# Three graph-attention layers with two top-two mixture-of-experts feed-forward layers

A Trainium2 kernel in raw Bass, and a series of changes to it. Each change is traced through the code, then its result is given.

The 3125 nodes are kept as 25 windows of 125 rows, and the edges are handled as 46 blocks of ten 125-edge tiles. In `edges`, `sp` loads indices, codes and gates, `pool` gathers source rows into `rowbuf`, and `pe`, `act` and `dve` form scores, a running segment maximum, weights and weighted sums, with most buffers doubled by block parity. `experts` ranks the two best experts per node, scatters rows to `xs_tab`, runs blocks of 128 rows through two matmul layers with an activation between them, and gathers the results back. Engines are ordered by counted semaphores; several start with a credit, such as 2 on `s_sc`, so that the first blocks need no special case. Most semaphores belong to a phase, which clears them on `pool` and releases them, while `gather_sem` keeps its semaphores for the whole build.

## The inputs

The reference program's inputs, by name, type and shape:

~~~text
x: float32 [3125, 256]
src: int32 [53125]
dst: int32 [53125]
L0_gnn_W1: float32 [256, 256]
L0_gnn_a1_src: float32 [4, 64]
L0_gnn_a1_dst: float32 [4, 64]
L0_gnn_W2: float32 [256, 256]
L0_gnn_a2_src: float32 [1, 256]
L0_gnn_a2_dst: float32 [1, 256]
L0_ffn_gate_w: float32 [256, 16]
L0_ffn_gate_b: float32 [16]
L0_ffn_w1: float32 [16, 256, 512]
L0_ffn_b1: float32 [16, 512]
L0_ffn_w2: float32 [16, 512, 256]
L0_ffn_b2: float32 [16, 256]
L0_ffn_gamma: float32 [256]
L0_ffn_beta: float32 [256]
L1_gnn_W_qkv: float32 [256, 768]
L1_gnn_b_qkv: float32 [768]
L1_gnn_W_out: float32 [256, 256]
L1_gnn_b_out: float32 [256]
L1_ffn_Wr: float32 [256, 8]
L1_ffn_br: float32 [8]
L1_ffn_ln_g: float32 [8, 256]
L1_ffn_ln_b: float32 [8, 256]
L1_ffn_W1: float32 [8, 256, 1024]
L1_ffn_b1: float32 [8, 1024]
L1_ffn_W2: float32 [8, 1024, 256]
L1_ffn_b2: float32 [8, 256]
~~~

## The kernel

This version passes the check below. Parts that the changes do not touch are left out, as marked.

~~~python
from contextlib import ExitStack, contextmanager
import numpy as np
import concourse.bass as bass
from concourse import mybir
F32 = mybir.dt.float32
I32 = mybir.dt.int32
ALU = mybir.AluOpType
ACT = mybir.ActivationFunctionType
AX = mybir.AxisListType.X
N, D, E = 3125, 256, 53125
W = 125
NW = N // W
NV = NW + 1
NT = E // W
G = 10
NB = 46
NP = NB * G
PC = 4
PQ = NP // PC
HEAD = W
FAR = -3.0e38
MAGIC = 12582912.0
EPS = 1e-5
KC = D // 128
assert NP >= NT + NW - 1 and NB % 2 == 0 and NP % PC == 0 and NV % 2 == 0
FFN = [dict(E=16, F=512), dict(E=8, F=1024)]
for _f in FFN:
    _f["NBLK"] = (2 * N - _f["E"]) // 128 + _f["E"]
    _f["FC"] = _f["F"] // 128
    _f["o2"] = KC * _f["F"]
    _f["ob"] = _f["o2"] + _f["FC"] * D
    _f["og"] = _f["ob"] + _f["FC"]
    _f["PK"] = _f["og"] + 2 * KC
SLOTS = 128 * max(f["NBLK"] for f in FFN)
ATT = [dict(H=4, ROW=260), dict(H=1, ROW=257), dict(H=8, ROW=512)]
def build(nc, t):
    with ExitStack() as top:
        def sb(name, shape, dt=F32, stack=top):
            return stack.enter_context(nc.sbuf_tensor(name, shape, dt))
        sems = [[]]
        def sem(name):
            sems[-1].append(nc.alloc_semaphore(name=name))
            return sems[-1][-1]
        def gather_sem(name):
            return top.enter_context(nc.semaphore(name))
        @contextmanager
        def phase():
# ... lines 48 to 54 left out
                    def _(pool):
                        for s in mine:
                            pool.sem_clear(s)
            for s in mine:
                nc.release_semaphore(s)
        v, a, g = nc.vector, nc.scalar, nc.gpsimd
        gate_tab = nc.dram_tensor("gate_tab", (NP, W + 1), F32).ap()
        code_tab = nc.dram_tensor("code_tab", (NP, W), F32).ap()
        srcs_tab = nc.dram_tensor("srcs_tab", (NB, W, G), I32).ap()
        row_tab = [nc.dram_tensor(f"row_tab{l}", (NV * W, ATT[l]["ROW"]), F32).ap() for l in range(3)]
        head_tab = [nc.dram_tensor(f"head_tab{l}", (NP, D + 2 * ATT[l]["H"]), F32).ap() for l in range(3)]
        xs_tab = nc.dram_tensor("xs_tab", (SLOTS, D), F32).ap()
        ys_tab = nc.dram_tensor("ys_tab", (SLOTS, D), F32).ap()
# ... lines 68 to 88 left out
        with phase() as ph:
            def ps(name, shape):
                return ph.enter_context(nc.psum_tensor(name, shape, F32))
# ... lines 92 to 141 left out
            def _(sp):
                for k in range(2):
                    sp.dma_start(ends_i[0:1, k, :], t["ends"][k:k + 1, :]).then_inc(s_in, 16)
                sp.dma_start(xcur[:, 0:NW, :], t["x"].rearrange("(w p) d -> p w d", p=W)).then_inc(s_in, 16)
                sp.wait_ge(s_zero, 1)
                for k in range(SLOTS * D // (128 * 4096)):
                    sp.dma_start(xs_tab.rearrange("(k p r) d -> k p (r d)", p=128, r=4096 // D)[k],
                                 zero[:]).then_inc(s_out, 16)
                sp.wait_ge(s_rows, 1)
                sp.dma_start(gate_tab.rearrange("(c p) e -> p c e", p=PQ), gate[:]).then_inc(s_out, 16)
                sp.dma_start(code_tab.rearrange("(c p) e -> p c e", p=PQ), dco[:]).then_inc(s_out, 16)
                sp.wait_ge(s_cols, 1)
                sp.dma_start(srcs_tab.rearrange("n p g -> p n g"),
                             srcp[:].rearrange("p (n g) -> p n g", g=G)).then_inc(s_out, 16)
                sp.wait_ge(s_out, 16 * (3 + SLOTS * D // (128 * 4096)))
            @block.gpsimd
            def _(pool):
                g.memset(ones[:], 1.0).then_inc(s_const, 1)
                pool.wait_ge(s_const, 1)
                g.affine_select(out=ident[:], in_=ones[:], compare_op=ALU.is_equal, fill=0.0, base=0,
                                pattern=[[-1, 128]], channel_multiplier=1).then_inc(s_const, 1)
                g.iota(iota_row[:], pattern=[[1, 128]], base=0, channel_multiplier=0,
                       allow_small_or_imprecise_dtypes=True).then_inc(s_const, 1)
                g.iota(iota_col[:], pattern=[[1, 1]], base=0, channel_multiplier=1,
                       allow_small_or_imprecise_dtypes=True).then_inc(s_const, 1)
                g.iota(tnum[:], pattern=[[1, NT]], base=0, channel_multiplier=0,
                       allow_small_or_imprecise_dtypes=True).then_inc(s_const, 1)
                g.iota(bnum[:], pattern=[[PQ, PC]], base=0, channel_multiplier=1,
                       allow_small_or_imprecise_dtypes=True).then_inc(s_const, 1)
                pool.wait_ge(s_tb, 1)
                for c in range(PC):
                    g.indirect_dma_start(out=er_i[:, c, :], out_offset=None, in_=t["edges"],
                                         in_offset=bass.IndirectOffsetOnAxis(ap=tb_i[:, c:c + 1], axis=0)
                                         ).then_inc(s_er, 16)
                pool.wait_ge(s_er, 16 * PC)
            @block.tensor
            def _(pe):
                pe.wait_ge(s_const, 6)
                pe.wait_ge(s_stair, 1)
                for k in range(2):
                    last = mm(p_b[:, k, 0:NT], ones[0:1, 0:PQ], stair[0:1, k, :], start=True, stop=True)
                last.then_inc(s_bc, 1)
                pe.wait_ge(s_rows, 1)
                for c in range(PC):
                    for k, (out, src) in enumerate(((p_t[0], mco[:, c, :]), (p_t[1], st[:, c, :]),
                                                    (p_t[2], er[:, c, W + 2:2 * W + 2]))):
                        nc.tensor.transpose(out[:, c * PQ:(c + 1) * PQ], src, ident[0:PQ, 0:PQ])
                    nc.tensor.transpose(p_w[:, c * PQ:(c + 1) * PQ], wb[:, c:c + 1], ident[0:PQ, 0:PQ])
                    last = mm(p_h[:, c * PQ:(c + 1) * PQ], hdst[:, c:c + 1].to_broadcast([PQ, 8]),
                              ident[0:PQ, 0:PQ], start=True, stop=True)
                last.then_inc(s_tr, 1)
                pe.wait_ge(s_hf, 1)
                for c in range(PC):
                    last = nc.tensor.transpose(p_b[:, 0, c:c + 1], hr2[0:1, c * PQ:(c + 1) * PQ],
                                               ident[0:1, 0:1])
                last.then_inc(s_trd, 1)
            @block.vector
            def _(dve):
# ... lines 200 to 203 left out
                dve.wait_ge(s_in, 48)
                dve.wait_ge(s_const, 6)
                vd(v.tensor_copy(ends[:], ends_i[:]))
                vd(v.tensor_scalar(low[:], ends[:], -(W // 2) * 1.0, 1.0 / W, ALU.add, ALU.mult))
# ... lines 208 to 267 left out
                v.tensor_copy(hfirst[:], p_b[:, 0, 0:PC])
        def norm_stats(dve, src, s_var, s_std):
            with dve.Fori(0, NV) as w:
                v.bn_stats(stats[:, bass.ds(w, 1), :].rearrange("p a b -> p (a b)"),
# ... lines 272 to 280 left out
            v.tensor_tensor(lt[0][:], lt[0][:], lt[1][:], ALU.add)
            v.drain().then_inc(s_var, 1)
            dve.wait_ge(s_std, 1)
            vd(v.reciprocal(rstd[:], lt[2][:]))
        def norm_apply(dve, src, dst):
# ... lines 286 to 290 left out
            v.drain()
        def norm_sqrt(act, s_var, s_std):
            act.wait_ge(s_var, 1)
            a.activation(lt[2][:], lt[0][:], ACT.Sqrt).then_inc(s_std, 1)
        def sem2(name):
            return [sem(f"{name}{k}") for k in range(2)]
        def project(name, src, cols, loads, wt, emit, norm=False, dve_first=None, pe_first=None,
                    rows=None, row_dram=None, frees=None):
            nb = (cols + 511) // 512
            with phase() as ph:
                slot = sb(name + "slot", [W, 2, D], F32, ph)
                tr = sb(name + "tr", [128, 2, KC, 128], F32, ph)
                p_tr = [ph.enter_context(nc.psum_tensor(f"{name}p_tr{k}", [128, 512], F32)) for k in range(2)]
                p_o = [ph.enter_context(nc.psum_tensor(f"{name}p_o{k}", [128, 512 * nb], F32)) for k in range(2)]
# ... lines 305 to 313 left out
                def _(sp):
                    for dst, dram in loads:
                        sp.dma_start(dst, dram, allow_slow_non_contiguous=True).then_inc(s_load, 16)
                    if rows is not None:
                        for k in range(2):
                            sp.sem_inc(s_row[k], 16)
                        with sp.Fori(0, NV // 2) as i:
                            for k in range(2):
                                sp.wait_ge(s_emit, i * 2 + k + 3)
                                sp.dma_start(row_dram[bass.ds(i * (2 * W) + k * W, W), :],
                                             rows[k][:]).then_inc(s_row[k], 16)
                        for k in range(2):
                            sp.wait_ge(s_row[k], 16 * (NV // 2 + 1))
                    sp.wait_ge(s_load, 16 * len(loads))
                @block.scalar
                def _(act):
                    act.sem_inc(s_feat, 2)
                    if norm:
                        norm_sqrt(act, s_var, s_std)
                    with act.Fori(0, NV // 2) as i:
                        for k in range(2):
                            act.wait_ge(s_turn, i * 2 + k + 3)
                            act.wait_ge(s_prod, i * 2 + k + 1)
                            a.activation(tr[:, k, :, 0:W],
                                         p_tr[k][:, 0:256].rearrange("p (c w) -> p c w", c=KC)[:, :, 0:W],
                                         ACT.Copy).then_inc(s_feat, 1)
# ... lines 340 to 396 left out
        def edges(l, acc, scale):
            H, RW, dots = ATT[l]["H"], D + 2 * ATT[l]["H"], l == 2
            V0 = D if dots else 0
            GW = V0 + RW
            GH = G * H
            name = f"e{l}_"
            with phase() as ph:
                rowbuf = [sb(f"{name}rowbuf{k}", [W, G, GW], F32, ph) for k in range(2)]
                idx = [sb(f"{name}idx{k}", [W, G], I32, ph) for k in range(2)]
                codet = [sb(f"{name}codet{k}", [W, G * W], F32, ph) for k in range(2)]
                gates = [sb(f"{name}gates{k}", [GH, W + 1], F32, ph) for k in range(2)]
                hot = [sb(f"{name}hot{k}", [W, G, W + 1], F32, ph) for k in range(2)]
                zb = [sb(f"{name}zb{k}", [W + 1, G, RW], F32, ph) for k in range(2)]
                prod = sb(f"{name}prod", [W, 3, 2 * D], F32, ph) if dots else sb(f"{name}prod", [W, GH], F32, ph)
                sc = sb(f"{name}sc", [W, GH], F32, ph)
                df = sb(f"{name}df", [W, GH], F32, ph)
                fw = sb(f"{name}fw", [GH, W], F32, ph)
                mx = sb(f"{name}mx", [GH, W], F32, ph)
                p_q = [ph.enter_context(nc.psum_tensor(f"{name}p_q{k}", [W, 512], F32)) for k in range(2)]
                p_z = [ph.enter_context(nc.psum_tensor(f"{name}p_z{k}", [W + 1, 512], F32)) for k in range(2)]
                p_sc = ph.enter_context(nc.psum_tensor(f"{name}p_sc", [GH, 512], F32))
                p_m = ph.enter_context(nc.psum_tensor(f"{name}p_m", [W, 512], F32))
                s_ld = sem2(name + "ld")
                s_go = sem(name + "go")
                s_seen = sem(name + "seen")
                s_rows = [gather_sem(f"{name}rows{k}") for k in range(2)]
                s_codet = sem(name + "codet")
                s_hot = sem(name + "hot")
                s_q = sem(name + "q")
                s_mul = sem(name + "mul")
                s_red = sem(name + "red")
                s_sc = sem(name + "sc")
                s_tsc = sem(name + "tsc")
                s_fw = sem(name + "fw")
                s_mx = sem(name + "mx")
                s_tm = sem(name + "tm")
                s_df = sem(name + "df")
                s_w = sem(name + "w")
                s_wv = sem(name + "wv")
                s_z = sem(name + "z")
                s_zb = sem(name + "zb")
                s_acc = sem(name + "acc")
                s_hs = sem2(name + "hs")
                block = ph.enter_context(nc.Block())
                NG = G // 2
                def dmas(n, par, each):
                    return n * (each // 2) + (each - par * (each // 2))
                @block.sync
                def _(sp):
                    with sp.Fori(0, NB // 2) as i:
                        for par in range(2):
                            n = i * 2 + par
                            sp.wait_ge(s_mx, n + 1)
                            sp.dma_start(idx[par][:], srcs_tab[bass.ds(n, 1)].rearrange("a p g -> (a p) g")
                                         ).then_inc(s_ld[par], 16)
                            sp.dma_start(codet[par][:],
                                         code_tab[bass.ds(n * G, G), :].rearrange("(o g) e -> o (g e)", o=1)
                                         .to_broadcast([W, G * W])).then_inc(s_ld[par], 16)
                            sp.dma_start(gates[par][:],
                                         gate_tab[bass.ds(n * G, G), :].unsqueeze(1)
                                         .to_broadcast([G, H, W + 1])).then_inc(s_ld[par], 16)
                    for par in range(2):
                        sp.wait_ge(s_ld[par], 48 * (NB // 2))
                @block.gpsimd
                def _(pool):
                    with pool.Fori(0, NB // 2) as i:
                        for par in range(2):
                            n = i * 2 + par
                            pool.wait_ge(s_ld[par], dmas(n, par, 48))
                            pool.wait_ge(s_z, n * G + G)
                            pool.sem_inc(s_go, 1)
                            for q in range(G):
                                g.indirect_dma_start(
                                    out=rowbuf[par][:, q, 0:ATT[l]["ROW"]], out_offset=None, in_=row_tab[l],
                                    in_offset=bass.IndirectOffsetOnAxis(ap=idx[par][:, q:q + 1], axis=0)
                                ).then_inc(s_rows[par], 16)
# ... lines 473 to 495 left out
                def _(pe):
                    pe.sem_inc(s_z, 2 * G)
                    with pe.Fori(0, NB // 2) as i:
                        for par in range(2):
# ... lines 500 to 503 left out
                            if dots:
                                for q in range(NG):
                                    pe.wait_ge(s_mul, n * NG + (q + 1))
                                    for r in range(2):
                                        last = mm(p_q[(par * NG + q) % 2][:, r * D:(r + 1) * D],
# ... lines 509 to 512 left out
                            else:
                                pe.wait_ge(s_sc, n + 1)
                                for q in range(G):
                                    last = mm(p_q[par][:, q * H:(q + 1) * H], codet[par][:, q * W:(q + 1) * W],
                                              dwin[:, bass.ds(wins[q], 1), 0:H].rearrange("p a b -> p (a b)"),
                                              start=True, stop=True)
                                last.then_inc(s_q, 1)
                            pe.wait_ge(s_sc, n + 3)
                            pe.sem_inc(s_seen, 1)
                            nc.tensor.transpose(p_sc[:, 0:W], sc[:], ident[0:W, 0:W]).then_inc(s_tsc, 1)
                            pe.wait_ge(s_mx, n + 3)
                            pe.sem_inc(s_seen, 1)
                            nc.tensor.transpose(p_m[:, 0:GH], mx[:], ident[0:GH, 0:GH]).then_inc(s_tm, 1)
                            pe.wait_ge(s_hot, n + 1)
                            pe.wait_ge(s_wv, n + 1)
# ... lines 528 to 532 left out
                def _(dve):
                    v.memset(acc[:], 0.0).then_inc(s_acc, 2 * G)
                    dve.sem_inc(s_mul, 2)
                    dve.sem_inc(s_sc, 2)
                    dve.sem_inc(s_mx, 2)
                    def add_up(n, par, pairs):
                        for q in pairs:
                            w = dve.value_load(wtab[0:1, bass.ds(n * G + q, 1)], min_val=0, max_val=NW)
                            into = acc[:, bass.ds(w, 1), :].rearrange("p a b -> p (a b)")
                            dve.wait_ge(s_zb, n * G + (q + 3))
                            dve.wait_ge(s_acc, n * G + (q + 2 * G))
                            v.tensor_tensor(into, into, zb[par][:, q, :], ALU.add).then_inc(s_acc, 1)
                    def scores(n, par):
                        dve.wait_ge(s_ld[par], dmas(n, par, 48))
                        v.tensor_scalar(codet[par][:], codet[par][:], iota_col[0:W, :], None,
                                        ALU.is_equal).then_inc(s_codet, 1)
                        v.tensor_tensor(hot[par][:], iota_row[0:W, 0:W + 1].unsqueeze(1).to_broadcast([W, G, W + 1]),
                                        mcode[:, bass.ds(n * G, G)].unsqueeze(2).to_broadcast([W, G, W + 1]),
                                        ALU.is_equal).then_inc(s_hot, 1)
                        dve.wait_ge(s_rows[par], dmas(n, par, 16 * G))
                        if dots:
                            def multiply(q):
                                if q >= 3:
                                    dve.wait_ge(s_red, n * NG + (q - 2))
                                dve.wait_ge(s_q, n * NG + (q + 1))
                                v.tensor_tensor(prod[:, q % 3, :].rearrange("p (r d) -> p r d", r=2),
                                                rowbuf[par][:, 2 * q:2 * q + 2, 0:D],
                                                p_q[(par * NG + q) % 2][:].rearrange("p (r d) -> p r d", r=2),
                                                ALU.mult).then_inc(s_mul, 1)
                            multiply(0)
                            for q in range(NG):
                                if q + 1 < NG:
                                    multiply(q + 1)
                                dve.wait_ge(s_mul, n * NG + (q + 3))
                                v.tensor_reduce(sc[:, 2 * H * q:2 * H * (q + 1)],
                                                       prod[:, q % 3, :].rearrange("p (h d) -> p h d", d=D // H),
                                                       AX, ALU.add).then_inc(s_red, 1)
                            dve.wait_ge(s_red, n * NG + NG)
                            dve.sem_inc(s_sc, 1)
                        else:
                            dve.wait_ge(s_q, n + 1)
                            v.tensor_tensor(prod[:].rearrange("p (g h) -> p g h", h=H),
                                            rowbuf[par][:, :, D:D + H],
                                            p_q[par][:, 0:GH].rearrange("p (g h) -> p g h", h=H),
                                            ALU.add).then_inc(s_mul, 1)
                            dve.wait_ge(s_mul, n + 3)
                            v.scalar_tensor_tensor(out=sc[:], in0=prod[:], scalar=0.2, in1=prod[:],
                                                   op0=ALU.mult, op1=ALU.max).then_inc(s_sc, 1)
                    def weights(n, par, between):
                        between(0)
                        dve.wait_ge(s_tsc, n + 1)
                        v.tensor_tensor_scan(out=fw[:], data0=gates[par][:, 0:W], data1=p_sc[:, 0:W], initial=FAR,
                                             op0=ALU.add, op1=ALU.max).then_inc(s_fw, 1)
                        between(1)
# ... lines 587 to 591 left out
                        dve.wait_ge(s_tm, n + 1)
                        v.tensor_tensor(df[:], sc[:], p_m[:, 0:GH], ALU.subtract).then_inc(s_df, 1)
                        v.tensor_tensor(rowbuf[par][:, :, V0 + D + H:V0 + RW],
                                        p_m[:, 0:GH].rearrange("p (g h) -> p g h", h=H),
                                        first[:, bass.ds(n * G, G)].unsqueeze(2).to_broadcast([W, G, H]), ALU.mult)
                        between(3)
# ... lines 598 to 612 left out
        def merge(l, acc, scale, finish):
            H, RW = ATT[l]["H"], D + 2 * ATT[l]["H"]
            name = f"m{l}_"
            with phase() as ph:
# ... lines 617 to 626 left out
                p_r = ph.enter_context(nc.psum_tensor(name + "p_r", [8, 512], F32))
                p_c = ph.enter_context(nc.psum_tensor(name + "p_c", [PQ, 512], F32))
                p_w = [ph.enter_context(nc.psum_tensor(f"{name}p_w{k}", [W, 512], F32)) for k in range(2)]
# ... lines 630 to 637 left out
                def _(sp):
                    sp.dma_start(hrows[:], head_tab[l].rearrange("(c p) r -> p c r", p=PQ)).then_inc(s_in, 16)
                    sp.wait_ge(s_in, 16)
                @block.gpsimd
                def _(pool):
                    g.iota(winof[:], pattern=[[W, NV]], base=0, channel_multiplier=0,
                           allow_small_or_imprecise_dtypes=True).then_inc(s_iota, 1)
# ... lines 645 to 667 left out
                def _(act):
                    act.sem_inc(s_ev, 2)
                    act.wait_ge(s_hx, 1)
                    a.activation(hr[:], hx[:], ACT.Exp, scale=scale).then_inc(s_hr, 1)
                    with act.Fori(0, NV // 2) as i:
                        for k in range(2):
                            act.wait_ge(s_p, i * 2 + k + 3)
                            a.activation(acc2[:, bass.ds(i * 2 + k, 1), :].rearrange("p a b -> p (a b)"),
                                         p_w[k][:, 0:RW], ACT.Copy).then_inc(s_ev, 1)
                    act.wait_ge(s_sh, 1)
                    a.activation(sm[0][:], sm[0][:], ACT.Exp, scale=scale)
                    a.activation(sm[1][:], sm[1][:], ACT.Exp, scale=scale).then_inc(s_ex, 1)
# ... lines 680 to 740 left out
        def experts(f, last_layer):
            cf = FFN[f]
            NE, FC, NBLK = cf["E"], cf["FC"], cf["NBLK"]
            name = f"x{f}_"
            with ExitStack() as keep:
                logit = sb(name + "logit", [W, NV, NE], F32, keep)
                wt2 = [sb(f"{name}wt{k}", [W, NW], F32, keep) for k in range(2)]
                pos = [sb(f"{name}pos{k}", [W, NW], I32, keep) for k in range(2)]
                bexp = sb(name + "bexp", [1, NBLK], I32, keep)
                with phase() as ph:
# ... lines 751 to 757 left out
                with phase() as ph:
                    def arr(n, shape=(W, NW, NE)):
                        return sb(name + n, list(shape), F32, ph)
                    lg = logit[:, 0:NW, :]
                    order = arr("order", (W, NE))
                    eq, key, lg2, both, base, rank = [arr(n) for n in ("eq", "key", "lg2", "both", "base", "rank")]
                    oh = [arr("oh0"), arr("oh1")]
                    top1, top2, kmax, dd, ee = [arr(n, (W, NW)) for n in ("top1", "top2", "kmax", "dd", "ee")]
                    colt, reset, run = [arr(n, (W, NE, NW)) for n in ("colt", "reset", "run")]
                    steps = arr("steps", (W, NW))
                    nblk, cend, zer = [arr(n, (W, NE)) for n in ("nblk", "cend", "zer")]
                    lower = arr("lower", (W, W))
                    bnum = arr("bnum", (1, NBLK))
                    bcmp = arr("bcmp", (1, NBLK, NE))
                    bsum = arr("bsum", (1, NBLK))
                    p_rank = ph.enter_context(nc.psum_tensor(name + "p_rank", [W, 512], F32))
                    p_col = ph.enter_context(nc.psum_tensor(name + "p_col", [W, 512], F32))
                    s_const, s_both, s_ranks, s_dd, s_ee, s_pos, s_var, s_std = [
                        sem(name + n) for n in ("const", "both", "ranks", "dd", "ee", "pos", "var", "std")]
                    s_sent = gather_sem(name + "sent")
                    block = ph.enter_context(nc.Block())
                    @block.gpsimd
                    def _(pool):
                        g.iota(order[:], pattern=[[-1, NE]], base=NE, channel_multiplier=0,
                               allow_small_or_imprecise_dtypes=True).then_inc(s_const, 1)
                        g.iota(steps[:], pattern=[[128, NW]], base=0, channel_multiplier=0,
                               allow_small_or_imprecise_dtypes=True).then_inc(s_const, 1)
                        g.iota(bnum[:], pattern=[[1, NBLK]], base=0, channel_multiplier=0,
                               allow_small_or_imprecise_dtypes=True).then_inc(s_const, 1)
                        g.affine_select(out=lower[:], in_=ones[0:W, 0:W], compare_op=ALU.is_ge, fill=0.0, base=-1,
                                        pattern=[[1, W]], channel_multiplier=-1).then_inc(s_const, 1)
                        pool.wait_ge(s_pos, 1)
                        for w in range(NW):
                            for k in range(2):
                                g.indirect_dma_start(out=xs_tab, in_=z[:, w, :], in_offset=None,
                                                     out_offset=bass.IndirectOffsetOnAxis(ap=pos[k][:, w:w + 1], axis=0)
                                                     ).then_inc(s_sent, 16)
                        pool.wait_ge(s_sent, 16 * 2 * NW)
                    @block.tensor
                    def _(pe):
                        pe.wait_ge(s_both, 1)
                        flat = both[:].rearrange("p w e -> p (w e)")
                        mm(p_rank[:, 0:NW * NE], lower[:], flat, start=True, stop=True)
                        mm(p_col[:, 0:NW * NE], ones[0:W, 0:W], flat, start=True, stop=True).then_inc(s_ranks, 1)
                    @block.scalar
                    def _(act):
                        act.wait_ge(s_dd, 1)
                        a.activation(ee[:], dd[:], ACT.Exp).then_inc(s_ee, 1)
                        if f == 1:
                            norm_sqrt(act, s_var, s_std)
                    @block.vector
                    def _(dve):
                        def wide(ap):
                            return ap.unsqueeze(2).to_broadcast([W, NW, NE])
                        def each(ap):
                            return ap.unsqueeze(1).to_broadcast([W, NW, NE])
                        dve.wait_ge(s_const, 4)
                        def pick(src, best, hot):
                            vd(v.tensor_reduce(best[:], src, AX, ALU.max))
# ... lines 817 to 825 left out
                        v.tensor_tensor(dd[:], top2[:], top1[:], ALU.subtract)
                        v.drain().then_inc(s_both, 1)
                        dve.sem_inc(s_dd, 1)
                        dve.wait_ge(s_ee, 1)
                        vd(v.tensor_scalar(dd[:], ee[:], 1.0, None, ALU.add))
                        vd(v.reciprocal(wt2[0][:], dd[:]))
                        v.tensor_tensor(wt2[1][:], ee[:], wt2[0][:], ALU.mult)
                        v.memset(reset[:], 1.0)
                        dve.wait_ge(s_ranks, 1)
                        v.tensor_copy(colt[:], p_col[:, 0:NW * NE].rearrange("p (w e) -> p e w", e=NE))
                        v.memset(zer[:], 0.0)
# ... lines 837 to 855 left out
                        for k in range(2):
                            vd(v.tensor_tensor(key[:], rank[:], oh[k][:], ALU.mult))
                            vd(v.tensor_reduce(top1[:], key[:], AX, ALU.add))
                            vd(v.tensor_copy(pos[k][:], top1[:]))
                        vd(v.tensor_tensor(bcmp[:], cend[0:1, :].unsqueeze(1).to_broadcast([1, NBLK, NE]),
                                           bnum[:].unsqueeze(2).to_broadcast([1, NBLK, NE]), ALU.is_le))
                        vd(v.tensor_reduce(bsum[:], bcmp[:], AX, ALU.add))
                        vd(v.tensor_scalar(bexp[:], bsum[:], NE - 1.0, None, ALU.min))
                        if f == 1:
                            norm_stats(dve, z, s_var, s_std)
                            norm_apply(dve, z, z)
                        v.drain().then_inc(s_pos, 1)
                with phase() as ph:
                    pack = [sb(f"{name}pack{k}", [128, cf["PK"]], F32, ph) for k in range(2)]
                    b2 = [sb(f"{name}b2{k}", [1, D], F32, ph) for k in range(2)]
                    xb = [sb(f"{name}xb{k}", [128, D], F32, ph) for k in range(2)]
                    xt = [sb(f"{name}xt{k}", [128, KC, 128], F32, ph) for k in range(2)]
                    ht = [sb(f"{name}ht{k}", [128, FC, 128], F32, ph) for k in range(2)]
                    yb = [sb(f"{name}yb{k}", [128, D], F32, ph) for k in range(2)]
                    p_x = [ph.enter_context(nc.psum_tensor(f"{name}p_x{k}", [128, 512], F32)) for k in range(2)]
                    p_h = [ph.enter_context(nc.psum_tensor(f"{name}p_h{k}", [128, max(4, FC), 128], F32)) for k in range(2)]
                    p_y = [ph.enter_context(nc.psum_tensor(f"{name}p_y{k}", [128, 512], F32))
                           for k in range(2)] if FC == 4 else None
                    if p_y is None:
                        p_y = [ph.enter_context(nc.psum_tensor(f"{name}p_y{k}", [128, 512], F32)) for k in range(2)]
                    s_w = sem2(name + "w")
                    s_xt = sem(name + "xtp")
                    s_xs = sem(name + "xs")
                    s_h = sem(name + "h")
                    s_hs = sem(name + "hs")
                    s_y = sem(name + "y")
                    s_ys = sem(name + "ys")
                    s_st = sem2(name + "st")
                    block = ph.enter_context(nc.Block())
                    @block.sync
                    def _(sp):
                        for k in range(2):
                            sp.sem_inc(s_st[k], 16)
                        def load(b, k):
                            e = sp.value_load(bexp[0:1, bass.ds(b, 1)], min_val=0, max_val=NE - 1)
                            sp.wait_ge(s_y, b + 1)
                            sp.dma_start(xb[k][:], xs_tab[bass.ds(b * 128, 128), :]).then_inc(s_w[k], 16)
                            sp.dma_start(pack[k][:], t[f"pack{f}"][bass.ds(e, 1)].rearrange("a p c -> (a p) c")
                                         ).then_inc(s_w[k], 16)
                            sp.dma_start(b2[k][:], t[f"b2_{f}"][bass.ds(e, 1), :]).then_inc(s_w[k], 16)
                        def store(b, k):
# ... lines 902 to 915 left out
                    def _(pe):
                        pe.sem_inc(s_xt, 2)
                        pe.sem_inc(s_y, 2)
                        def hidden(b, k):
                            pe.wait_ge(s_w[k], b * 24 + (48 - 24 * k))
# ... lines 921 to 924 left out
                            last.then_inc(s_xt, 1)
                            pe.wait_ge(s_hs, b * FC + FC)
                            pe.wait_ge(s_xs, b + 3)
                            for j in range(FC):
                                for c in range(KC):
                                    o = c * cf["F"] + j * 128
                                    last = mm(p_h[k][:, j, :], pack[k][:, o:o + 128], xt[k][:, c, :],
                                              start=c == 0, stop=c == KC - 1)
                                last.then_inc(s_h, 1)
                        def output(b, k):
                            pe.wait_ge(s_ys, b + 1)
                            mm(p_y[k][:, 0:D], ones[0:1, :], b2[k][:], start=True, stop=False)
                            for j in range(FC):
                                pe.wait_ge(s_hs, b * FC + (j + 1 + 2 * FC))
                                o = cf["o2"] + j * D
                                last = mm(p_y[k][:, 0:D], ht[k][:, j, :], pack[k][:, o:o + D],
                                          start=False, stop=j == FC - 1)
                            last.then_inc(s_y, 1)
                        hidden(0, 0)
                        with pe.Fori(0, NBLK // 2 - 1) as i:
                            for k in range(2):
                                hidden(i * 2 + k + 1, 1 - k)
                                output(i * 2 + k, k)
                        hidden(NBLK - 1, 1)
                        output(NBLK - 2, 0)
                        output(NBLK - 1, 1)
                    @block.scalar
                    def _(act):
                        act.sem_inc(s_hs, 2 * FC)
                        with act.Fori(0, NBLK // 2) as i:
                            for k in range(2):
                                act.wait_ge(s_y, i * 2 + k + 1)
                                for j in range(FC):
                                    if j % 4 == 0:
                                        act.wait_ge(s_h, (i * 2 + k) * FC + (j + 4))
                                    a.activation(ht[k][:, j, :], p_h[k][:, j, :], ACT.Relu if f == 0 else ACT.Gelu,
                                                 bias=pack[k][:, cf["ob"] + j:cf["ob"] + j + 1]).then_inc(s_hs, 1)
                    @block.vector
                    def _(dve):
                        dve.sem_inc(s_xs, 2)
                        dve.sem_inc(s_ys, 2)
                        def features(b, k):
                            dve.wait_ge(s_xt, b + 3)
                            if f == 0:
                                v.tensor_copy(xt[k][:].rearrange("p c m -> p (c m)"), p_x[k][:, 0:D]).then_inc(s_xs, 1)
                            else:
                                for c in range(KC):
                                    last = v.tensor_scalar(xt[k][:, c, :], p_x[k][:, c * 128:(c + 1) * 128],
# ... lines 973 to 981 left out
                        with dve.Fori(0, NBLK // 2 - 1) as i:
                            for k in range(2):
                                features(i * 2 + k + 1, 1 - k)
                                result(i * 2 + k, k)
                        features(NBLK - 1, 1)
                        result(NBLK - 2, 0)
                        result(NBLK - 1, 1)
                with phase() as ph:
                    R = 5
                    got = [[sb(f"{name}got{r}_{k}", [W, D], F32, ph) for k in range(2)] for r in range(R)]
                    gb2 = sb(name + "gamma", [W, 2, D], F32, ph)
                    wide = sb(name + "wide", [W, NW, D], F32, ph) if f == 0 else None
                    s_got = [gather_sem(f"{name}got{r}") for r in range(R)]
                    s_used, s_g, s_var, s_std, s_out, s_c = [sem(name + n) for n in ("used", "gam", "var2", "std2", "out", "c")]
                    block = ph.enter_context(nc.Block())
                    @block.gpsimd
                    def _(pool):
                        for w in range(NW):
                            if w >= R:
                                pool.wait_ge(s_used, w - R + 1)
                            for k in range(2):
                                g.indirect_dma_start(out=got[w % R][k][:], out_offset=None, in_=ys_tab,
                                                     in_offset=bass.IndirectOffsetOnAxis(ap=pos[k][:, w:w + 1], axis=0)
                                                     ).then_inc(s_got[w % R], 16)
                    @block.scalar
                    def _(act):
                        if f == 0:
                            norm_sqrt(act, s_var, s_std)
                    @block.vector
                    def _(dve):
                        into = z if f == 0 else xcur
                        c = 0
                        for w in range(NW):
                            dve.wait_ge(s_got[w % R], 32 * (w // R + 1))
                            v.scalar_tensor_tensor(out=into[:, w, :], in0=got[w % R][0][:], scalar=wt2[0][:, w:w + 1],
                                                   in1=into[:, w, :], op0=ALU.mult, op1=ALU.add).then_inc(s_c, 1)
                            dve.wait_ge(s_c, w + 1)
                            v.scalar_tensor_tensor(out=into[:, w, :], in0=got[w % R][1][:], scalar=wt2[1][:, w:w + 1],
                                                   in1=into[:, w, :], op0=ALU.mult, op1=ALU.add).then_inc(s_used, 1)
                        if f == 0:
                            dve.wait_ge(s_g, 32)
                            v.drain()
                            norm_stats(dve, z, s_var, s_std)
                            norm_apply(dve, z, z)
                            vd(v.tensor_tensor(wide[:], z[:, 0:NW, :],
                                               gb2[:, 0:1, :].to_broadcast([W, NW, D]), ALU.mult))
                            v.tensor_tensor(xcur[:, 0:NW, :], xcur[:, 0:NW, :],
                                            gb2[:, 1:2, :].to_broadcast([W, NW, D]), ALU.add)
                            v.drain()
                            v.tensor_tensor(xcur[:, 0:NW, :], xcur[:, 0:NW, :], wide[:], ALU.add)
                    @block.sync
                    def _(sp):
                        if f == 0:
                            for k, n in enumerate(("gamma", "beta")):
                                sp.dma_start(gb2[:, k, :], t[n].to_broadcast([W, D])).then_inc(s_g, 16)
                            sp.wait_ge(s_g, 32)
                        else:
                            sp.wait_ge(s_used, NW)
                            sp.dma_start(t["out"].rearrange("(w p) d -> p w d", p=W), xcur[:, 0:NW, :]).then_inc(s_out, 16)
                            sp.wait_ge(s_out, 16)
        with ExitStack() as gat:
            for l in range(2):
                H, RW = ATT[l]["H"], D + 2 * ATT[l]["H"]
                src = z if l == 0 else None
                with phase() as ph:
# ... lines 1047 to 1050 left out
                    p_a = ph.enter_context(nc.psum_tensor(f"p_a{l}", [128, 512], F32))
# ... lines 1052 to 1064 left out
                        def _(dve):
                            v.memset(amat[:], 0.0)
                            v.drain().then_inc(s_am, 1)
                        @pre.sync
                        def _(sp):
                            sp.wait_ge(s_am, 1)
                            n = 0
                            for k, nm in enumerate(("src", "dst")):
                                for h in range(H):
                                    for o in range(h * (D // H), (h + 1) * (D // H), min(128, D // H)):
                                        m = min(128, D // H)
                                        sp.dma_start(amat[o % 128:o % 128 + m, o // 128, k * H + h:k * H + h + 1],
                                                     t[f"a{l}_{nm}"][o:o + m, :]).then_inc(s_ld2, 16)
                                        n += 1
                            sp.wait_ge(s_ld2, 16 * n)
# ... lines 1080 to 1099 left out
        DH = D // ATT[2]["H"]
# ... lines 1101 to 1111 left out
        with phase() as ph:
            RW = D + 2 * ATT[2]["H"]
# ... lines 1114 to 1137 left out
def kernel(**inputs):
# ... lines 1139 to 1172 left out
    t = {k: nc.dram_tensor("in_" + k, val.shape, mybir.dt.from_np(val.dtype), kind="ExternalInput").ap()
         for k, val in arrays.items()}
    t["out"] = nc.dram_tensor("out_0", (N, D), F32, kind="ExternalOutput").ap()
# ... lines 1176 to 1179 left out
~~~

## The check

Each version is built for the chip and then run in the instruction-level simulator with its race detector on. The run must end, and the outputs must be finite and agree with the reference within bounds. A version can fail by a data race (a PSUM bank conflict among them), a semaphore race, a deadlock, NaN or inf, wrong values, a read of memory that it has not written, or a refusal by the build. The simulator fills memory that was never written with NaN and refuses most reads of bytes that still belong to an earlier tile.

## Change 1, to the kernel above

~~~diff
--- before.py
+++ after.py
@@ -955,8 +955,7 @@
                             for k in range(2):
                                 act.wait_ge(s_y, i * 2 + k + 1)
                                 for j in range(FC):
-                                    if j % 4 == 0:
-                                        act.wait_ge(s_h, (i * 2 + k) * FC + (j + 4))
+                                    act.wait_ge(s_h, (i * 2 + k) * FC + (j + 1))
                                     a.activation(ht[k][:, j, :], p_h[k][:, j, :], ACT.Relu if f == 0 else ACT.Gelu,
                                                  bias=pack[k][:, cf["ob"] + j:cf["ob"] + j + 1]).then_inc(s_hs, 1)
                     @block.vector
@@ -991,7 +990,7 @@
                     got = [[sb(f"{name}got{r}_{k}", [W, D], F32, ph) for k in range(2)] for r in range(R)]
                     gb2 = sb(name + "gamma", [W, 2, D], F32, ph)
                     wide = sb(name + "wide", [W, NW, D], F32, ph) if f == 0 else None
-                    s_got = [gather_sem(f"{name}got{r}") for r in range(R)]
+                    s_got = [sem(f"{name}got{r}") for r in range(R)]
                     s_used, s_g, s_var, s_std, s_out, s_c = [sem(name + n) for n in ("used", "gam", "var2", "std2", "out", "c")]
                     block = ph.enter_context(nc.Block())
                     @block.gpsimd
~~~

The change makes the scalar engine wait on `s_h` before every activation rather than every fourth, and allocates the `s_got` semaphores through `sem` instead of `gather_sem`. Two things are to be checked: whether `p_h[k][:, j, :]` can be read safely while `pe` writes later columns of `p_h[k]`, and whether semaphores that indirect DMAs increment may be cleared and released at the phase's end.

For `f` = 0, `FC` is 512 / 128 = 4, so `p_h[k]` holds 4 × 128 fp32 per partition, 2048 bytes: one PSUM bank for all four j. `pe` fills them in turn with `KC` = 2 matmuls each, and `last.then_inc(s_h, 1)` fires once per j. In block 0 the new wait `(i * 2 + k) * FC + (j + 1)` is 1 for j = 0. `act` then reads `p_h[0][:, 0, :]` with only the first pair of matmuls ordered before it, while `pe` goes on to j = 1, 2 and 3; its waits on `s_hs` and `s_xs` stand ahead of the j loop.

The Trainium skill, page "PSUM — Partial Sum Buffer", forbids two engines in one bank and quadrant at once, disjoint columns included; the chip raises a collision and does not arbitrate. Both sides span 128 partitions, so the read of j = 0 conflicts with the writes of j = 1, 2 and 3.

Each `s_got[r]` receives five windows × 2 × 16 = 160, and `dve` waits up to `32 * (w // R + 1)` = 160, so every increment is awaited. That place does not decide; the shared bank does.

Verdict: it fails with a data race.

Result: the version failed with a data race.

~~~text
PsumBankConflict: PSUM bank conflict (core 0): Activation READ(x0_p_h0) and the earlier PE WRITE(x0_p_h0) both use PSUM bank 2, partitions 0-31, and nothing orders them: the earlier instruction is PE instruction #2606 and engine Activation is only synchronized with PE instructions through #2600. Two engines may not access one 2048-byte PSUM bank within the same 32-partition quadrant at the same time, reads included and whether or not their bytes overlap (here partitions 0-127 on PE and 0-127 on Activation): the bank is one single-ported RAM per partition and the hardware does not arbitrate. On trn2 the NEFF runs to completion and NRT reports TRAINIUM_NC_ERROR_TYPE_PSUM_COLLISION (NRT_EXEC_COMPLETED_WITH_ERR, code 1004), a colliding read can return corrupted data and a colliding Activation or DVE write is mostly dropped; measured for every pairing of a PE write, an Activation read or write and a DVE read or write in one block, clean across quadrants and across banks. Order the two with a semaphore wait, or put them on different banks. (neuron-cc's scheduler fences such pairs, in a pass concourse does not run; Tile serializes the accesses to each PSUM bank.)
[cut]
~~~

## Change 2, to the kernel above

~~~diff
--- before.py
+++ after.py
@@ -407,7 +407,7 @@
                 gates = [sb(f"{name}gates{k}", [GH, W + 1], F32, ph) for k in range(2)]
                 hot = [sb(f"{name}hot{k}", [W, G, W + 1], F32, ph) for k in range(2)]
                 zb = [sb(f"{name}zb{k}", [W + 1, G, RW], F32, ph) for k in range(2)]
-                prod = sb(f"{name}prod", [W, 3, 2 * D], F32, ph) if dots else sb(f"{name}prod", [W, GH], F32, ph)
+                prod = sb(f"{name}prod", [W, 2, 2 * D], F32, ph) if dots else sb(f"{name}prod", [W, GH], F32, ph)
                 sc = sb(f"{name}sc", [W, GH], F32, ph)
                 df = sb(f"{name}df", [W, GH], F32, ph)
                 fw = sb(f"{name}fw", [GH, W], F32, ph)
@@ -424,7 +424,6 @@
                 s_hot = sem(name + "hot")
                 s_q = sem(name + "q")
                 s_mul = sem(name + "mul")
-                s_red = sem(name + "red")
                 s_sc = sem(name + "sc")
                 s_tsc = sem(name + "tsc")
                 s_fw = sem(name + "fw")
@@ -552,10 +551,8 @@
                         dve.wait_ge(s_rows[par], dmas(n, par, 16 * G))
                         if dots:
                             def multiply(q):
-                                if q >= 3:
-                                    dve.wait_ge(s_red, n * NG + (q - 2))
                                 dve.wait_ge(s_q, n * NG + (q + 1))
-                                v.tensor_tensor(prod[:, q % 3, :].rearrange("p (r d) -> p r d", r=2),
+                                v.tensor_tensor(prod[:, q % 2, :].rearrange("p (r d) -> p r d", r=2),
                                                 rowbuf[par][:, 2 * q:2 * q + 2, 0:D],
                                                 p_q[(par * NG + q) % 2][:].rearrange("p (r d) -> p r d", r=2),
                                                 ALU.mult).then_inc(s_mul, 1)
@@ -564,11 +561,10 @@
                                 if q + 1 < NG:
                                     multiply(q + 1)
                                 dve.wait_ge(s_mul, n * NG + (q + 3))
-                                v.tensor_reduce(sc[:, 2 * H * q:2 * H * (q + 1)],
-                                                       prod[:, q % 3, :].rearrange("p (h d) -> p h d", d=D // H),
-                                                       AX, ALU.add).then_inc(s_red, 1)
-                            dve.wait_ge(s_red, n * NG + NG)
-                            dve.sem_inc(s_sc, 1)
+                                last = v.tensor_reduce(sc[:, 2 * H * q:2 * H * (q + 1)],
+                                                       prod[:, q % 2, :].rearrange("p (h d) -> p h d", d=D // H),
+                                                       AX, ALU.add)
+                            last.then_inc(s_sc, 1)
                         else:
                             dve.wait_ge(s_q, n + 1)
                             v.tensor_tensor(prod[:].rearrange("p (g h) -> p g h", h=H),
~~~

The change cuts `prod` from three slots to two in the `dots` case, removes `s_red`, and lets the last `tensor_reduce` increment `s_sc`. Two things are to be checked: whether `multiply` overwrites a slot of `prod` only after the `tensor_reduce` that reads it has finished, and whether all of `sc` is written and visible to its readers when `s_sc` is incremented.

With two slots and `NG` = 5, the vector queue in block 0 holds `multiply(0)` into slot 0, `multiply(1)` into slot 1, the reduction of slot 0 for q = 0, then `multiply(2)` into slot 0 again. The only wait between that reduction and the last write is `dve.wait_ge(s_q, n * NG + (q + 1))`, for 3. `s_q` counts products of `pe`, whose matmuls for q = 2 stand behind `pe.wait_ge(s_mul, n * NG + (q + 1))`, also 3: the credit of 2 plus `multiply(0)`. The reduction now increments nothing at q = 0, so no chain leads from its end to `multiply(2)`.

Only queue order is left between the read and the write. The Trainium skill, page "VectorE: DVE Perf Modes", calls the drain between two ops a start-to-start gap and not a data-visibility fence. The write of `prod` is unordered against the reduction still reading that slot, which is a data race.

As to `sc`, five reductions of 2 × `H` = 16 columns cover all 80, and the one for q = 4 increments `s_sc`. The slot conflict comes at q = 2, before that increment is issued, so it is met first.

Verdict: it fails with a data race.

Result: the version failed with a data race.

~~~text
RaceCondition: Single-core race (core 0)
WRITE(e2_prod) without proper synchronization with prior op READ(e2_prod) which is DVE instruction #2872, but this WRITE is only synchronized with DVE instructions through #2870.
Prior Instruction I-7852 : DVE TensorReduce wait:S[e2_mul]>=3 out=[dt.float32@e2_sc_set:[[80, 125], [1, 16]]] in=[dt.float32@e2_prod_set:[[1024, 125], [32, 16], [1, 32]]] op=AluOpType.add axis=AxisListType.X 
Current Instruction I-7854 : DVE TensorTensor wait:S[e2_q]>=3 out=[dt.float32@e2_prod_set:[[1024, 125], [1, 512]]] in=[dt.float32@e2_rowbuf0_set+2112:[[5280, 125], [528, 2], [1, 256]], dt.float32@e2_p_q0_set:[[512, 125], [1, 512]]] op=AluOpType.mult  update:S[e2_mul]++1
~~~

## Change 3, to the kernel above

~~~diff
--- before.py
+++ after.py
@@ -412,10 +412,12 @@
                 df = sb(f"{name}df", [W, GH], F32, ph)
                 fw = sb(f"{name}fw", [GH, W], F32, ph)
                 mx = sb(f"{name}mx", [GH, W], F32, ph)
-                p_q = [ph.enter_context(nc.psum_tensor(f"{name}p_q{k}", [W, 512], F32)) for k in range(2)]
+                NG = G // 2
+                p_q = [ph.enter_context(nc.psum_tensor(f"{name}p_q{k}", [W, 512], F32))
+                       for k in range(NG if dots else 2)]
                 p_z = [ph.enter_context(nc.psum_tensor(f"{name}p_z{k}", [W + 1, 512], F32)) for k in range(2)]
-                p_sc = ph.enter_context(nc.psum_tensor(f"{name}p_sc", [GH, 512], F32))
-                p_m = ph.enter_context(nc.psum_tensor(f"{name}p_m", [W, 512], F32))
+                p_turn = ph.enter_context(nc.psum_tensor(f"{name}p_turn", [128, 512], F32))
+                p_sc, p_m = p_turn[0:GH, 0:W], p_turn[0:W, W:W + GH]
                 s_ld = sem2(name + "ld")
                 s_go = sem(name + "go")
                 s_seen = sem(name + "seen")
~~~

The change allocates `NG` tensors for `p_q` in the `dots` case and makes `p_sc` and `p_m` slices of one PSUM tensor, `p_turn`. Two things are to be checked: whether transposes into one slice of `p_turn` are ordered against vector reads of the other, and whether all PSUM tensors open in `edges` fit the eight banks.

`p_sc` is columns 0 to 124 of `p_turn`, and `p_m` starts at column 125 and ends within 205 of 512, so they share a bank but no bytes. The transpose into `p_m` stands behind `pe.wait_ge(s_mx, n + 3)`, one increment per block above the credit of 2. `sp` uses the same count before it overwrites `gates[par]`, which the scan reads together with `p_sc`; that increment follows the scan. The next transpose into `p_sc` stands behind `pe.wait_ge(s_sc, n + 3)`. The next scores stand on the vector queue behind `df` and the `rowbuf` multiply on the line after it, the printed readers of `p_m`. The vector queue is strict FIFO (the Trainium skill, "PSUM — Partial Sum Buffer"), and a wait on `s_mul` or `s_red` for a later instruction precedes the increment. Transposes and reads alternate.

Rows of 512 fp32 fill one bank of 2048 bytes. With `dots`, `edges` opens 5 `p_q`, 2 `p_z` and 1 `p_turn`, eight banks; otherwise 2 + 2 + 1 = 5. The index `(par * NG + q) % 2` stays inside the longer list.

Verdict: it passes the check.

Result: the version passed the check.
